# A change to a kernel

A Trainium2 kernel in raw Bass. Each change is traced through the code before it is run; then its result is given, and at the end why.

## The reference

~~~python
import numpy as np
import jax
import jax.numpy as jnp
def _softmax(x, axis=-1):
    return jax.nn.softmax(x, axis=axis)
def _gelu(x):
    return jax.nn.gelu(x, approximate=True)
def _silu(x):
    return jax.nn.silu(x)
def _sigmoid(x):
    return jax.nn.sigmoid(x)
def _layernorm(x, axis=-1, eps=1e-05):
    m = jnp.mean(x, axis=axis, keepdims=True)
    v = jnp.var(x, axis=axis, keepdims=True)
    return (x - m) / jnp.sqrt(v + eps)
def _scatter_add(tgt, idx, src, axis=0):
    return tgt.at[idx].add(src)
def _segment_sum(src, seg, n):
    return jax.ops.segment_sum(src, seg, n)
kernel_name = 'mk_adaln_d1_jaxref_r4_e3b618'
def setup_inputs(seed: int=0):
    np.random.seed(seed)
    _w = jnp.asarray
    def _L0_attn_setup():
        import jax, jax.numpy as jnp
        import numpy as np
        import math
        HIDDEN = 256
        key = jax.random.key(seed)
        kx, kq, kk, kv = jax.random.split(key, 4)
        B, S, H = (4, 1024, HIDDEN)
        scale = 1.0 / math.sqrt(H)
        x = jax.random.normal(kx, (B, S, H), dtype=jnp.float32)
        Wq = jax.random.normal(kq, (H, H), dtype=jnp.float32) * scale
        Wk = jax.random.normal(kk, (H, H), dtype=jnp.float32) * scale
        Wv = jax.random.normal(kv, (H, H), dtype=jnp.float32) * scale
        return {'x': x, 'Wq': Wq, 'Wk': Wk, 'Wv': Wv}
    _L0_attn_in = _L0_attn_setup()
    def _L0_ffn_setup():
        import jax, jax.numpy as jnp
        import numpy as np
        from jax import lax
        D = 256
        E = 8
        F = 1024
        TOP_K = 2
        key = jax.random.key(seed)
        ks = jax.random.split(key, 8)
        s = 0.02
        return {'x': jax.random.normal(ks[0], (4, 512, D), dtype=jnp.float32), 'gate_w': jax.random.normal(ks[1], (D, E), dtype=jnp.float32) * s, 'gate_b': jnp.zeros((E,), dtype=jnp.float32), 'w1': jax.random.normal(ks[2], (E, D, F), dtype=jnp.float32) * s, 'b1': jnp.zeros((E, F), dtype=jnp.float32), 'w2': jax.random.normal(ks[3], (E, F, D), dtype=jnp.float32) * s, 'b2': jnp.zeros((E, D), dtype=jnp.float32)}
    _L0_ffn_in = _L0_ffn_setup()
    _L0_c = _w((lambda *s: np.random.randn(*s).astype(np.float32) * 0.05)(8, 256))
    _L0_wmod = _w((lambda *s: np.random.randn(*s).astype(np.float32) * 0.05)(256, 6 * 256) * 256 ** (-0.5))
    _d = {'L0_attn_x': _L0_attn_in['x'], 'L0_attn_Wq': _L0_attn_in['Wq'], 'L0_attn_Wk': _L0_attn_in['Wk'], 'L0_attn_Wv': _L0_attn_in['Wv'], 'L0_ffn_gate_w': _L0_ffn_in['gate_w'], 'L0_ffn_gate_b': _L0_ffn_in['gate_b'], 'L0_ffn_w1': _L0_ffn_in['w1'], 'L0_ffn_b1': _L0_ffn_in['b1'], 'L0_ffn_w2': _L0_ffn_in['w2'], 'L0_ffn_b2': _L0_ffn_in['b2'], 'L0_c': _L0_c, 'L0_wmod': _L0_wmod}
    _x0 = _d['L0_attn_x']
    _d['L0_attn_x'] = jax.random.normal(jax.random.fold_in(jax.random.key(seed), 1), (8, 512, 256), dtype=_x0.dtype)
    del _x0
    return _d
def reference(L0_attn_x, L0_attn_Wq, L0_attn_Wk, L0_attn_Wv, L0_ffn_gate_w, L0_ffn_gate_b, L0_ffn_w1, L0_ffn_b1, L0_ffn_w2, L0_ffn_b2, L0_c, L0_wmod):
    def _L0_attn_ref(x, Wq, Wk, Wv):
        import jax, jax.numpy as jnp
        import numpy as np
        import math
        HIDDEN = 256
        B, S, H = x.shape
        q = jnp.einsum('bsh,oh->bso', x, Wq)
        k = jnp.einsum('bsh,oh->bso', x, Wk)
        v = jnp.einsum('bsh,oh->bso', x, Wv)
        scores = jnp.einsum('bqh,bkh->bqk', q, k) / jnp.sqrt(jnp.float32(H))
        causal = jnp.tril(jnp.ones((S, S), dtype=bool))
        scores = jnp.where(causal[None, :, :], scores, -jnp.inf)
        att = jax.nn.softmax(scores, axis=-1)
        return jnp.einsum('bqk,bkh->bqh', att, v)
    def _L0_ffn_ref(x, gate_w, gate_b, w1, b1, w2, b2):
        import jax, jax.numpy as jnp
        import numpy as np
        from jax import lax
        D = 256
        E = 8
        F = 1024
        TOP_K = 2
        B, S, _ = x.shape
        flat = x.reshape(-1, D)
        T = flat.shape[0]
        logits = flat @ gate_w + gate_b
        topv, topi = lax.top_k(logits, TOP_K)
        topw = jax.nn.softmax(topv.astype(jnp.float32), axis=-1).astype(x.dtype)
        routing = jnp.zeros_like(logits).at[jnp.arange(T)[:, None], topi].set(topw)
        def body(acc, params):
            W1e, b1e, W2e, b2e, we = params
            h = jax.nn.gelu(flat @ W1e + b1e, approximate=False)
            out = h @ W2e + b2e
            return (acc + out * we[:, None], None)
        init = jnp.zeros_like(flat)
        final, _ = lax.scan(body, init, (w1, b1, w2, b2, routing.T))
        return final.reshape(B, S, D)
    x = L0_attn_x
    mod = (_silu(L0_c) @ L0_wmod).reshape(L0_c.shape[0], 6, 1, -1)
    sa, ca, ga, sb, cb, gb = (mod[:, 0], mod[:, 1], mod[:, 2], mod[:, 3], mod[:, 4], mod[:, 5])
    ga = (2 * (ga >= 0) - 1) * jnp.maximum(jnp.abs(ga), 0.25)
    gb = (2 * (gb >= 0) - 1) * jnp.maximum(jnp.abs(gb), 0.25)
    h = _layernorm(x, axis=-1) * (1 + ca) + sa
    x = x + ga * _L0_attn_ref(h, L0_attn_Wq, L0_attn_Wk, L0_attn_Wv)
    h = _layernorm(x, axis=-1) * (1 + cb) + sb
    x = x + gb * _L0_ffn_ref(h, L0_ffn_gate_w, L0_ffn_gate_b, L0_ffn_w1, L0_ffn_b1, L0_ffn_w2, L0_ffn_b2)
    return x
_drawn_inputs = setup_inputs
def setup_inputs(seed=0):
    import zlib
    import numpy as np
    out = dict(_drawn_inputs(seed))
    spreads = {'L0_ffn_gate_b': (0.0, 0.49), 'L0_ffn_b1': (0.0, 0.8), 'L0_ffn_b2': (0.0, 0.45)}
    factors = {'L0_ffn_w1': 2.913, 'L0_ffn_w2': 2.717}
    for name, (base, spread) in spreads.items():
        noise = np.random.default_rng([zlib.crc32(name.encode()), seed]).standard_normal(out[name].shape)
        drawn = base * np.exp(spread * noise) if base else spread * noise
        out[name] = jnp.asarray(drawn.astype(out[name].dtype))
    for name, factor in factors.items():
        out[name] = (out[name] * factor).astype(out[name].dtype)
    return out
~~~

## The kernel

This version passes the check below. Parts that the changes do not touch are left out, as marked.

~~~python
from contextlib import ExitStack
import concourse.bass as bass
from concourse import mybir
from concourse.alu_op_type import AluOpType as ALU
F32 = mybir.dt.float32
F32R = mybir.dt.float32r
BF16 = mybir.dt.bfloat16
I32 = mybir.dt.int32
U32 = mybir.dt.uint32
ACT = mybir.ActivationFunctionType
AX = mybir.AxisListType
P = 128
B, S, D = 8, 512, 256
NB = S // P
KD = D // P
E, F = 8, 1024
KF = F // P
NT = B * S
TT = 256
TB = TT // P
CAP = NT + TT
TILES = 2 * NT // TT + E
GB, RW, ID, ROW = D, 2 * D, 2 * D + E, 2 * D + 2 * E
# ... lines 24 to 28 left out
class Batch:
    def __init__(self, val, half, pair):
        self.val, self.half, self.pair = val, half, pair
    def next(self):
        return Batch(self.val + 1, 1 - self.half, self.pair + self.half)
    def prev(self):
        return Batch(self.val - 1, 1 - self.half, self.pair - (1 - self.half))
def wait(eng, sem, count):
    if isinstance(count, int) and count <= 0:
        return
    eng.wait_ge(sem, count + 1)
def start(eng, *sems):
    for sem in sems:
        eng.sem_inc(sem, 1)
class Chain:
    def __init__(self, eng, sem, per, times):
        self.eng, self.sem, self.per, self.base, self.n = eng, sem, per, times * per, 0
    def so_far(self):
        return self.sem, self.base + self.n
    def step(self, ins):
        self.n += 1
        assert self.n <= self.per
        ins.then_inc(self.sem, 1)
    def done(self):
        wait(self.eng, *self.so_far())
# ... lines 54 to 63 left out
def there(b, more=0):
    return b is not None and not (isinstance(b.val, int) and b.val + more >= B)
# ... lines 66 to 71 left out
def layer(nc, x, Wq, Wk, Wv, gate_w, gate_b, w1, b1, w2, b2, c, wmod, out):
    ctx = ExitStack()
    with ctx:
# ... lines 75 to 78 left out
        lists = nc.dram_tensor("lists", [E * CAP, ROW], F32).ap()
# ... lines 80 to 99 left out
        def s1(name, shape, dt=F32):
            return sb(name, shape, dt, one)
# ... lines 102 to 118 left out
        gbias = s1("gbias", [P, NB, E])
# ... lines 120 to 128 left out
        xa = [s1(f"xa{n}", [P, NB, D]) for n in range(2)]
        xr = [s1(f"xr{n}", [P, NB, D]) for n in range(2)]
        mb = [s1(f"mb{n}", [P, 3, D]) for n in range(2)]
        mt = [s1(f"mt{n}", [P, 4]) for n in range(2)]
        xn = [s1(f"xn{n}", [P, NB, D]) for n in range(2)]
        st1 = s1("st1", [P, NB, 6])
        mv1 = s1("mv1", [P, NB, 2])
        ln1 = s1("ln1", [P, 4, NB])
        r1 = s1("r1", [P, NB])
        mean1 = s1("mean1", [P, NB])
        st2 = s1("st2", [P, NB, 6])
        mv2 = s1("mv2", [P, NB, 2])
        ln2 = s1("ln2", [P, 4, NB])
        r2 = s1("r2", [P, NB])
        hf = s1("hf", [P, KD, S])
        hh = [s1("hh0", [P, KD, S], F32R), batch1[0]]
# ... lines 145 to 156 left out
        rows = s1("rows", [P, 2 * NB, ROW])
        rows_i = rows[:, :, :].bitcast(I32)
# ... lines 159 to 166 left out
        before = s1("before", [P, NB + 1, E], BF16)
        dl = s1("dl", [P, NB])
        el = s1("el", [P, NB])
        wt = s1("wt", [P, 3, NB])
        ra = s1("ra", [P, NB, E])
        rb = s1("rb", [P, NB, E])
        pos = s1("pos", [P, NB, E])
        pt1 = s1("pt1", [P, 2, NB, E])
        slotf = s1("slotf", [P, 2, NB])
        slots = [s1(f"slots{n}", [P, 2, NB], I32) for n in range(2)]
        cnt = s1("cnt", [1, 4, E])
        cnti = s1("cnti", [1, 2, E], I32)
        unit = s1("unit", [1, E])
# ... lines 180 to 183 left out
        aux_i = aux[:, :, :].bitcast(I32)
# ... lines 185 to 192 left out
        ps = ctx.enter_context(nc.psum_tensor("ps", [P, 8, 512], F32))
        BANK_T, BANK_QA, BANK_QB, BANK_S, BANK_P, BANK_O = 0, 2, 3, 4, 6, 7
        BANK_H, BANK_Y, BANK_X, BANK_YT = 0, 4, 6, 7
        w_in = sem("w_in")
        consts = sem("consts")
        iotas = sem("iotas")
        setup_pe = sem("setup_pe")
        setup_act = sem("setup_act")
        setup_dve = sem("setup_dve")
        mod_out = sem("mod_out")
        xa_in = [sem(f"xa_in{n}") for n in range(2)]
        xr_in = [sem(f"xr_in{n}") for n in range(2)]
        mb_in = [sem(f"mb_in{n}") for n in range(2)]
        gb_in = [sem(f"gb_in{n}") for n in range(2)]
        x1_out = [sem(f"x1_out{n}") for n in range(2)]
        scattered = [sem(f"scattered{n}") for n in range(2)]
        rows_free = sem("rows_free")
        mt_ready = sem("mt_ready")
        l1a, l1b, l2a, l2b = sem("l1a"), sem("l1b"), sem("l2a"), sem("l2b")
        l1_act, l2_act = sem("l1_act"), sem("l2_act")
        xn_ready = sem("xn_ready")
        t_done = sem("t_done")
        h_full = sem("h_full")
        h_hi, h_lo = sem("h_hi"), sem("h_lo")
        q_done, q_hi, q_lo = sem("q_done"), sem("q_hi"), sem("q_lo")
        v_done, v_hi, v_lo = sem("v_done"), sem("v_hi"), sem("v_lo")
        s_done, neg_max, p_exp = sem("s_done"), sem("neg_max"), sem("p_exp")
        pt_done, pt_hi, pt_lo = sem("pt_done"), sem("pt_hi"), sem("pt_lo")
        o_done, r_inv, o_scaled = sem("o_done"), sem("r_inv"), sem("o_scaled")
        x1_ready = sem("x1_ready")
        h2_mid, h2_ready = sem("h2_mid"), sem("h2_ready")
        gt_done, g_full = sem("gt_done"), sem("g_full")
        lg_done, lg_read = sem("lg_done"), sem("lg_read")
        ra_s, rb_s, rc_s = sem("ra_s"), sem("rb_s"), sem("rc_s")
        el_done = sem("el_done")
        ps_done, ps_read = sem("ps_done"), sem("ps_read")
        cnt_done, tab_s = sem("cnt_done"), sem("tab_s")
# ... lines 230 to 233 left out
        w_hi, w_lo = sem("w_hi"), sem("w_lo")
# ... lines 235 to 237 left out
        x_hi, x_lo = sem("x_hi"), sem("x_lo")
        m1_done, g_act, g_hi, g_lo = sem("m1_done"), sem("g_act"), sem("g_hi"), sem("g_lo")
        m2_done, y_act, yt_done, y_sc = sem("m2_done"), sem("y_act"), sem("yt_done"), sem("y_sc")
        added = sem("added")
# ... lines 242 to 248 stand in the diff
            eng.wait_ge(over, 4)
        def tile_range(eng, e):
            def load(col, low, high):
                at = tab[0:1, col:col + 1] if isinstance(col, int) else tab[0:1, bass.ds(col, 1)]
                return eng.value_load(at, min_val=low, max_val=high)
            return load(e + 0, 0, TILES - 1), load(e + 1, 1, TILES), load(e + 9, 0, E * CAP)
        def wait_alone(eng, *waits):
            for sm, n in waits:
                (eng.wait_ge if any(sm is d for d in dma_sems) else lambda *w: wait(eng, *w))(sm, n)
            eng.sem_inc(passed, 1)
        @block.sync
        def _(sp):
            for dst, src in (
# ... lines 262 to 266 left out
                (gw[:, :, :], gate_w.rearrange("(j p) e -> p j e", p=P)),
                (rows80[0:E * KF, :], b1.rearrange("e (j p) -> (e j) p", p=P)),
# ... lines 269 to 275 stand in the diff
            def load_xa(b):
                sp.dma_start(xa[b.half][:, :, :], at(xb, b.val).rearrange("a p i d -> p (a i) d")) \
                  .then_inc(xa_in[b.half], 16)
            def load_stage(e):
                sp.dma_start(stage1[:, :, :], at(w1, e).rearrange("a (j p) f -> p (a j) f", p=P)).then_inc(st_in, 16)
                sp.dma_start(stage2[:, :, :], at(w2, e).rearrange("a (j p) d -> p (a j) d", p=P)).then_inc(st_in, 16)
            first = Batch(0, 0, 0)
            load_xa(first)
            load_xa(first.next())
            wait(sp, setup_dve, SETUP_MODS)
            sp.dma_start(modd, mods[:, :, :].rearrange("b m d -> b (m d)")).then_inc(mod_out, 16)
            load_stage(0)
            sp.wait_ge(mod_out, 16)
            def load_batch(b):
                sp.dma_start(xr[b.half][:, :, :], at(xb, b.val).rearrange("a p i d -> p (a i) d")) \
                  .then_inc(xr_in[b.half], 16)
                sp.dma_start(mb[b.half][:, :, :].rearrange("p m d -> p (m d)"),
                             at(modd, b.val)[:, 2 * D:5 * D].rearrange("a d -> (a d)").partition_broadcast(P)).then_inc(mb_in[b.half], 16)
            def load_gb(b):
                sp.dma_start(rows[:, b.half * NB:(b.half + 1) * NB, GB:GB + D],
                             at(modd, b.val)[:, 5 * D:6 * D].rearrange("a d -> (a d)").partition_broadcast(P)
                             .unsqueeze(1).to_broadcast([P, NB, D])).then_inc(gb_in[b.half], 16)
# ... lines 298 to 309 stand in the diff
                        sp.wait_ge(x1_out[g.half], 16 * (g.pair + 1))
                    load_batch(a)
                if b is not None:
# ... lines 313 to 327 stand in the diff
                  .then_inc(pad_out, 16)
            sp.wait_ge(pad_out, 16 * E)
            def load_xt(row):
                sp.dma_start(xt[:, :, :], lists[bass.ds(row, TT), 0:D].rearrange("(s p) d -> p s d", p=P)) \
                  .then_inc(xt_in, 16)
            def expert(e, half, later):
                lo, hi, base = tile_range(sp, e)
                with sp.Fori(lo, hi) as g:
                    row = nc.s_assert_within(sp.snap(g * TT + base), 0, E * CAP - TT,
                                             skip_runtime_bounds_check_because="a list's tiles lie within it")
                    wait(sp, x_done, g)
                    load_xt(row)
                if later == 2:
                    wait(sp, w_lo, 2 * e + 4)
                    load_stage(e + 2)
            over_experts(sp, expert)
            total = sp.value_load(tab[0:1, E:E + 1], min_val=E, max_val=TILES)
            wait(sp, x_done, total)
# ... lines 346 to 354 stand in the diff
            pool.memset(trib[:, :], 0.0).then_inc(consts, 1)
            pool.memset(onesb[:, :], 1.0).then_inc(consts, 1)
            pool.wait_ge(consts, 5)
            pool.affine_select(out=ident[:, :], in_=ident[:, :], compare_op=ALU.not_equal, fill=1.0,
                               base=0, pattern=[[-1, P]], channel_multiplier=1).then_inc(consts, 1)
            pool.affine_select(out=identb[:, :], in_=identb[:, :], compare_op=ALU.not_equal, fill=1.0,
                               base=0, pattern=[[-1, P]], channel_multiplier=1).then_inc(consts, 1)
            pool.affine_select(out=maskb[:, :], in_=maskb[:, :], compare_op=ALU.is_ge, fill=MASKED,
                               base=0, pattern=[[-1, P]], channel_multiplier=1).then_inc(consts, 1)
            pool.affine_select(out=trib[:, :], in_=trib[:, :], compare_op=ALU.is_ge, fill=1.0,
                               base=0, pattern=[[-1, P]], channel_multiplier=1).then_inc(consts, 1)
            pool.iota(iota8[:, :, :], [[0, NB], [1, E]], base=0, channel_multiplier=0,
                      allow_small_or_imprecise_dtypes=True).then_inc(iotas, 1)
            pool.iota(ecap[:, :, :], [[0, NB], [1, E]], base=0, channel_multiplier=0,
# ... lines 369 to 375 stand in the diff
            def split_rest(e, half):
                wait(pool, w_hi, 2 * (e + 1))
                pool.tensor_tensor(w1l[half][:, :, :], stage1[:, :, :], w1h[half][:, :, :].bitcast(F32),
# ... lines 379 to 392 stand in the diff
            def residual(b, i):
                wait(pool, o_scaled, NB * b.val + i + 1)
                if i == 0:
# ... lines 396 to 431 stand in the diff
            pool.wait_ge(pad_out, 16 * E)
            for half in range(2):
                pool.wait_ge(x1_out[half], 16 * (B // 2))
            def add_rows(g):
                wait_alone(pool, (y_sc, 2 * g + 2))
                for s in range(TB):
                    pool.indirect_dma_start(
# ... lines 439 to 442 left out
                pool.sem_inc(y_free, 1)
            def expert(e, half, later):
                lo, hi, base = tile_range(pool, e)
# ... lines 446 to 448 left out
                with pool.Fori(lo, hi) as g:
# ... lines 450 to 452 left out
                    pool.dma_start(aux[:, :, :], lists[bass.ds(row, TT), D:ROW]
                                   .rearrange("(s p) d -> p s d", p=P)).then_inc(aux_in, 16)
            over_experts(pool, expert)
            total = pool.value_load(tab[0:1, E:E + 1], min_val=E, max_val=TILES)
# ... lines 457 to 463 stand in the diff
            def seed(b, sem_in, per, buf, sem_out):
                wait(act, sem_in, per * (b.val + 1))
# ... lines 466 to 478 stand in the diff
                wait(act, pt_done, NB * b.val + i - 1)
                act.activation(pr[i % 2][:, 0:(i + 1) * P], ps[:, BANK_S + i % 2, 0:(i + 1) * P], ACT.Exp,
                               bias=nmax[:, i:i + 1], accum_out=rsum[:, i:i + 1]).then_inc(p_exp, 1)
            def probs_hi(b, i):
                wait(act, pt_done, NB * b.val + i + 1)
                wait(act, o_done, NB * b.val + i - 1)
                act.activation(pth[i % 2][:, 0:i + 1, :],
                               ps[:, BANK_P, 0:(i + 1) * P].rearrange("p (j q) -> p j q", q=P),
                               ACT.Copy).then_inc(pt_hi, 1)
            def queries_hi(b, m):
                wait(act, q_done, KD * b.val + m + 1)
                wait(act, s_done, NB * (b.val - 1))
                act.activation(qh[b.half][:, m, :], ps[:, BANK_QA + m, :], ACT.Copy).then_inc(q_hi, 1)
            def values_hi(b, p):
                wait(act, v_done, 2 * b.val + p + 1)
                wait(act, o_done, NB * (b.val - 1))
                act.activation(vh[b.half][:, 2 * p:2 * p + 2, :],
                               ps[:, BANK_QA + p, :].rearrange("p (i d) -> p i d", i=2), ACT.Copy).then_inc(v_hi, 1)
            def h2T(b):
                wait(act, gt_done, b.val + 1)
                wait(act, lg_done, b.val)
                for j in range(KD):
                    act.activation(h2f[:, j, :], ps[:, BANK_T + j, :], ACT.Copy).then_inc(g_full, 1)
            def exp_gap(b):
                wait(act, ra_s, RA * (b.val + 1))
                wait(act, rb_s, RB * b.val)
                act.activation(el[:, :], dl[:, :], ACT.Exp).then_inc(el_done, 1)
# ... lines 506 to 543 stand in the diff
            act.preload_act_table_set("gelu_and_others")
            wait(act, el_done, B)
            act.sem_inc(over, 1)
            phase_over(act)
            def tokens_hi(n):
                wait(act, x_done, n)
                act.activation(xth[:, :, :], ps[:, BANK_X, :].rearrange("p (j t) -> p j t", j=KD), ACT.Copy) \
                   .then_inc(x_hi, 1)
            tokens_hi(1)
            def expert(e, half, later):
                lo, hi, base = tile_range(act, e)
                wait(act, b_cur, e + 1)
                with act.Fori(lo, hi) as g:
                    for j in range(KF):
                        wait(act, m1_done, KF * g + j + 1)
                        act.activation(gf[:, j, :], ps[:, BANK_H + j % 4, 0:TT], ACT.Gelu,
                                       bias=bcur[half][:, j:j + 1]).then_inc(g_act, 1)
# ... lines 561 to 563 left out
                    for j in range(KD):
                        act.activation(yT[:, j, :], ps[:, BANK_Y + j, 0:TT], ACT.Identity,
                                       bias=bcur[half][:, KF + j:KF + j + 1]).then_inc(y_act, 1)
# ... lines 567 to 573 stand in the diff
            dve.wait_ge(consts, 9)
            dve.wait_ge(setup_pe, 1)
            ch.step(dve.tensor_copy(cT[:, :, :], ps[:, 0, 0:KD * B].rearrange("p (j b) -> p j b", j=KD)))
            dve.wait_ge(setup_act, 1)
            ch.step(dve.tensor_scalar(ecT[:, :, :], ecT[:, :, :], 1.0, None, ALU.add))
            ch.done()
# ... lines 580 to 609 left out
            ch.done()
            ch.step(dve.tensor_tensor(wvl[:, :, :], wv_ps, wvh[:, :, :].bitcast(F32), ALU.subtract))
            ch.step(dve.tensor_copy(biasT[:, :], ps[:, 0, 16:16 + E * (KF + KD)]))
            ch.step(dve.memset(before[:, NB, :], 0.0))
# ... lines 614 to 622 stand in the diff
                                  ALU.add).then_inc(b_cur, 1)
# ... lines 624 to 634 left out
            def refine(ln, r, chain):
                chain.step(dve.tensor_tensor(ln[:, 3, :], ln[:, 2, :], ln[:, 2, :], ALU.mult))
                chain.done()
                chain.step(dve.scalar_tensor_tensor(ln[:, 3, :], ln[:, 3, :], -0.5, ln[:, 0, :], ALU.mult, ALU.mult))
                chain.done()
                chain.step(dve.scalar_tensor_tensor(r[:, :], ln[:, 3, :], 1.5, ln[:, 2, :], ALU.add, ALU.mult))
            def norm1_a(b):
                wait(dve, xn_ready, NB * b.val)
                dve.wait_ge(xa_in[b.half], 16 * (b.pair + 1))
# ... lines 644 to 658 stand in the diff
                                  ALU.subtract).then_inc(q_lo, 1)
            def values_lo(b, p):
                wait(dve, v_hi, 2 * b.val + p + 1)
                dve.tensor_tensor(vl[b.half][:, 2 * p:2 * p + 2, :],
                                  ps[:, BANK_QA + p, :].rearrange("p (i d) -> p i d", i=2),
                                  vh[b.half][:, 2 * p:2 * p + 2, :].bitcast(F32), ALU.subtract).then_inc(v_lo, 1)
            def row_max(b, i):
                wait(dve, s_done, NB * b.val + i + 1)
                dve.tensor_reduce(nmax[:, i:i + 1], ps[:, BANK_S + i % 2, 0:(i + 1) * P], AX.X, ALU.max,
                                  negate=True).then_inc(neg_max, 1)
            def probs_lo(b, i):
                wait(dve, pt_hi, NB * b.val + i + 1)
                dve.tensor_tensor(ptl[i % 2][:, 0:i + 1, :],
                                  ps[:, BANK_P, 0:(i + 1) * P].rearrange("p (j q) -> p j q", q=P),
                                  pth[i % 2][:, 0:i + 1, :].bitcast(F32), ALU.subtract).then_inc(pt_lo, 1)
            def scale_out(b, i):
                wait(dve, o_done, NB * b.val + i + 1)
                if i == 0:
                    dve.wait_ge(mb_in[b.half], 16 * (b.pair + 1))
                dve.reciprocal(rinv[:, i:i + 1], rsum[:, i:i + 1]).then_inc(r_inv, 1)
                wait(dve, r_inv, NB * b.val + i + 1)
                wait(dve, x1_ready, NB * (b.val - 1) + i + 1)
                dve.scalar_tensor_tensor(ob[:, i, :], ps[:, BANK_O, (i % 2) * D:(i % 2 + 1) * D], rinv[:, i:i + 1],
                                         mb[b.half][:, 0, :], ALU.mult, ALU.mult).then_inc(o_scaled, 1)
# ... lines 683 to 742 left out
            def route_c(b):
                chain = Chain(dve, rc_s, RC, b.val)
                wait(dve, ps_done, b.val + 1)
                dve.tensor_tensor(pos[:, :, :], ps[:, BANK_QA, 0:NB * E].rearrange("p (i e) -> p i e", e=E),
                                  ecap[:, :, :], ALU.add).then_inc(ps_read, 1)
                wait(dve, ps_read, b.val + 1)
                chain.step(dve.tensor_tensor(pt1[:, 0, :, :], pos[:, :, :], o1[:, :, :], ALU.mult))
                chain.step(dve.tensor_tensor(pt1[:, 1, :, :], pos[:, :, :], o2[:, :, :], ALU.mult))
                chain.done()
                chain.step(dve.tensor_reduce(slotf[:, :, :], pt1[:, :, :, :], AX.X, ALU.add))
                chain.done()
                chain.step(dve.tensor_copy(slots[b.half][:, :, :], slotf[:, :, :]))
                ids = rows_i[:, b.half * NB:(b.half + 1) * NB, ID]
                chain.step(dve.tensor_scalar(ids, ids, float(2 * S), None, ALU.add))
            def iteration(k, a, b, g):
                more = there(a, 1)
                if k is None:
# ... lines 760 to 802 stand in the diff
                    route_a(g)
# ... lines 804 to 810 stand in the diff
                    route_c(g)
            over_batches(dve, iteration)
            tc = Chain(dve, tab_s, N_TAB, 0)
            dve.wait_ge(cnt_done, 1)
            tc.step(dve.tensor_copy(cnt[:, 0, :], ps[0:1, BANK_S, 0:E]))
            tc.done()
# ... lines 817 to 853 left out
            def expert(e, half, later):
                lo, hi, base = tile_range(dve, e)
# ... lines 856 to 875 left out
        def _(pe):
            start(pe, t_done, q_done, v_done, s_done, pt_done, o_done, gt_done, lg_done, ps_done, x_done,
                      m1_done, m2_done, yt_done)
            def three(out_, wh, wl, xh, xl, start, stop):
                pe.matmul(out_, wh, xh, start=start, stop=False)
# ... lines 881 to 887 stand in the diff
            pe.transpose(ps[:, 0, 16:16 + rb80], rows80[:, :], ident[0:rb80, 0:rb80]).then_inc(setup_pe, 1)
            wait(pe, setup_dve, SETUP_SILU)
            for n in range(3):
                for j in range(KD):
                    mm = pe.matmul(ps[0:B, 3 + n, :], cT[:, j, :], wmod_s[:, j, n * 512:(n + 1) * 512],
# ... lines 893 to 909 left out
            def tokens_T(b):
                wait(pe, xn_ready, NB * (b.val + 1))
                wait(pe, g_full, KD * (b.val - 2))
                for i in range(NB):
                    for j in range(KD):
                        mm = pe.transpose(ps[:, BANK_T + j, i * P:(i + 1) * P],
                                          xn[b.half][:, i, j * P:(j + 1) * P], ident[:, :])
                mm.then_inc(t_done, 1)
            def queries(b, m):
                wait(pe, h_lo, b.val + 1)
                if m == 0:
                    wait(pe, ps_read, b.val - 2)
                    wait(pe, v_lo, 2 * b.val - 1)
                else:
                    wait(pe, v_lo, 2 * b.val)
                    wait(pe, lg_read, b.val - 2)
                for j in range(KD):
                    mm = three(ps[:, BANK_QA + m, :], mh[:, j, m * P:(m + 1) * P], ml[:, j, m * P:(m + 1) * P],
                               hh[b.half][:, j, :], hl[b.half][:, j, :], j == 0, j == KD - 1)
                mm.then_inc(q_done, 1)
# ... lines 930 to 943 left out
            def scores(b, i):
                if i == 0:
                    wait(pe, q_lo, KD * (b.val + 1))
                wait(pe, p_exp, NB * b.val + i - 1)
                n = max(2, i + 1) * P
                tok = slice(i * P, (i + 1) * P)
                bank = ps[:, BANK_S + i % 2, :]
                for j in range(KD):
                    q_hi_, q_lo_ = qh[b.half][:, j, tok], ql[b.half][:, j, tok]
                    pe.matmul(bank[:, 0:n], q_hi_, hh[b.half][:, j, 0:n], start=(j == 0), stop=False)
                    if j == 0:
                        pe.matmul(bank[:, tok], identb[:, :], maskb[:, :], start=False, stop=False)
                    pe.matmul(bank[:, 0:n], q_hi_, hl[b.half][:, j, 0:n], start=False, stop=False)
                    mm = pe.matmul(bank[:, 0:n], q_lo_, hh[b.half][:, j, 0:n], start=False, stop=(j == KD - 1))
                mm.then_inc(s_done, 1)
            def probs_T(b, i):
                wait(pe, p_exp, NB * b.val + i + 1)
                wait(pe, pt_lo, NB * b.val + i)
                for j in range(i + 1):
                    mm = pe.transpose(ps[:, BANK_P, j * P:(j + 1) * P], pr[i % 2][:, j * P:(j + 1) * P], ident[:, :])
                mm.then_inc(pt_done, 1)
            def attend(b, i):
                wait(pe, pt_lo, NB * b.val + i + 1)
                if i == 0:
                    wait(pe, v_lo, 2 * (b.val + 1))
                wait(pe, o_scaled, NB * b.val + i)
                o = ps[:, BANK_O, (i % 2) * D:(i % 2 + 1) * D]
                for j in range(i + 1):
                    pe.matmul(o, pth[i % 2][:, j, :], vh[b.half][:, j, :], start=(j == 0), stop=False)
                    pe.matmul(o, pth[i % 2][:, j, :], vl[b.half][:, j, :], start=False, stop=False)
                    mm = pe.matmul(o, ptl[i % 2][:, j, :], vh[b.half][:, j, :], start=False, stop=(j == i))
                mm.then_inc(o_done, 1)
# ... lines 976 to 993 left out
            def places(b):
                wait(pe, ra_s, RA * (b.val + 1))
                n = b.val + 3
                wait(pe, v_lo, 2 * (min(n, B) if isinstance(n, int) else n) - 1)
# ... lines 998 to 1001 left out
            def iteration(k, a, b, g):
                if k is None:
                    tokens_T(a)
                    for m in range(KD):
                        queries(a, m)
# ... lines 1007 to 1031 stand in the diff
                    logits(g)
# ... lines 1033 to 1039 stand in the diff
            over_batches(pe, iteration)
            pe.matmul(ps[:, BANK_S, 0:E], onesb[:, :], before[:, NB, :], start=True, stop=True).then_inc(cnt_done, 1)
            pe.wait_ge(cnt_done, 1)
            pe.sem_inc(over, 1)
# ... lines 1044 to 1051 left out
            def result_T(g):
                wait(pe, y_act, KD * g)
# ... lines 1054 to 1078 left out
            def expert(e, half, later):
                lo, hi, base = tile_range(pe, e)
                wait_alone(pe, (w_lo, 2 * e + 2))
# ... lines 1082 to 1092 left out
            total = pe.value_load(tab[0:1, E:E + 1], min_val=E, max_val=TILES)
            result_T(total)
# ... lines 1095 to 1102 stand in the diff
    import numpy as np
    import concourse.bacc as bacc
# ... lines 1105 to 1115 left out
~~~

## The check

Each version is built for the chip and then run in the instruction-level simulator with its race detector on. The run must end, and the outputs must be finite and agree with the reference within bounds. A version can fail by a data race, a semaphore race, a deadlock, NaN or inf, wrong values, a read of memory that it has not written, or a refusal by the build. The simulator fills memory that was never written with NaN and refuses most reads of bytes that still belong to an earlier tile.

## Change 1, to the kernel above

~~~diff
--- before.py
+++ after.py
@@ -242,7 +242,7 @@
         y_free = sem("y_free")
         dma_sems = [*xa_in, *xr_in, *mb_in, *gb_in, *x1_out, *scattered, added, aux_in, xt_in, st_in]
         clear = sem("clear")
-        L1A, L1B, L2A, L2B, RA, RB, RC = 9, 3, 9, 3, 18, 6, 5
+        L1A, L1B, L2A, L2B, RA, RB, RC = 9, 4, 9, 3, 18, 6, 5
         N_TAB = 10
         block = ctx.enter_context(nc.Block())
         def phase_over(eng):
@@ -269,7 +269,7 @@
                 (rows80[E * KF:E * (KF + KD), :], b2.rearrange("e (j p) -> (e j) p", p=P)),
             ):
                 sp.dma_start(dst, src).then_inc(w_in, 16)
-            for i in range(2, NB):
+            for i in range(NB):
                 sp.dma_start(gbias[:, i, :], gate_b.partition_broadcast(P)).then_inc(w_in, 16)
             def at(ap, v):
                 return ap[bass.ds(v, 1)]
@@ -298,12 +298,16 @@
             def iteration(k, a, b, g):
                 if k is None:
                     load_batch(a)
+                    load_gb(a.next())
                     wait(sp, xn_ready, NB)
                     load_xa(a.next().next())
                     return
                 if there(k, 3):
                     wait(sp, xn_ready, NB * (k.val + 2))
                     load_xa(k.next().next().next())
+                if g is not None:
+                    wait(sp, rows_free, g.val)
+                    load_gb(g)
                 if a is not None:
                     if g is not None:
                         wait(sp, h2_ready, NB * (g.val + 1))
@@ -313,15 +317,13 @@
                     wait(sp, x1_ready, NB * (b.val + 1))
                     sp.dma_start(at(outb, b.val).rearrange("a p i d -> p (a i) d"), xr[b.half][:, :, :]) \
                       .then_inc(x1_out[b.half], 16)
-                    wait(sp, rows_free, b.val)
-                    load_gb(b)
             over_batches(sp, iteration)
             wait(sp, w_lo, 2)
             load_stage(1)
             phase_over(sp)
             for half in range(2):
                 sp.wait_ge(x1_out[half], 16 * (B // 2))
-                sp.wait_ge(scattered[half], SCATTERED(B // 2 - 1))
+                sp.wait_ge(scattered[half], 16 * 2 * NB * (B // 2 + half))
             with sp.Fori(0, E) as e:
                 end = sp.value_load(tab[0:1, bass.ds(e + 17, 1)], min_val=0, max_val=E * CAP - TT)
                 sp.dma_start(lists[bass.ds(end, TT), :].rearrange("(s p) c -> p s c", p=P), pad[:, :, :]) \
@@ -346,9 +348,7 @@
             load_xt(0)
         @block.gpsimd
         def _(pool):
-            start(pool, xn_ready, h_lo, x1_ready, w_lo, rows_free, y_free)
-            for n in range(2):
-                pool.dma_start(gbias[:, n, :], gate_b.partition_broadcast(P)).then_inc(scattered[n], 16)
+            start(pool, h_lo, x1_ready, w_lo, rows_free, y_free)
             pool.memset(ident[:, :], 0.0).then_inc(consts, 1)
             pool.memset(maskb[:, :], 0.0).then_inc(consts, 1)
             pool.memset(identb[:, :], 0.0).then_inc(consts, 1)
@@ -369,7 +369,9 @@
                       allow_small_or_imprecise_dtypes=True).then_inc(iotas, 1)
             pool.memset(rows[:, :, RW:ROW], 0.0).then_inc(iotas, 1)
             pool.memset(pad[:, :, :], 0.0).then_inc(iotas, 1)
-            pool.wait_ge(iotas, 4)
+            pool.memset(rows[:, NB:2 * NB, 0:D], 0.0).then_inc(iotas, 1)
+            pool.memset(slots[1][:, :, :], E * CAP).then_inc(iotas, 1)
+            pool.wait_ge(iotas, 6)
             pool.iota(rows_i[:, :, ID], [[P, 2 * NB]], base=-2 * S, channel_multiplier=1).then_inc(iotas, 1)
             pool.iota(pad[:, :, :].bitcast(I32)[:, :, ID], [[0, TB]], base=FAR, channel_multiplier=0).then_inc(iotas, 1)
             pool.tensor_scalar(ecap[:, :, :], ecap[:, :, :], float(CAP), 0.0, ALU.mult, ALU.add).then_inc(iotas, 1)
@@ -379,14 +381,9 @@
                                    ALU.subtract).then_inc(w_lo, 1)
                 pool.tensor_tensor(w2l[half][:, :, :], stage2[:, :, :], w2h[half][:, :, :].bitcast(F32),
                                    ALU.subtract).then_inc(w_lo, 1)
-            def normalise(b):
-                wait_alone(pool, (l1b, L1B * (b.val + 1)), (xa_in[b.half], 16 * (b.pair + 1)),
-                           (t_done, b.val - 1))
-                for i in range(NB):
-                    pool.tensor_scalar(xn[b.half][:, i, :], xa[b.half][:, i, :], mv1[:, i, 0:1], r1[:, i:i + 1],
-                                       ALU.subtract, ALU.mult).then_inc(xn_ready, 1)
             def hT_rest(b):
-                wait(pool, h_hi, b.val + 1)
+                wait(pool, h_hi, KD * (b.val + 1))
+                wait(pool, h_full, KD * (b.val + 1))
                 wait(pool, s_done, NB * (b.val - 1))
                 pool.tensor_tensor(hl[b.half][:, :, :], hf[:, :, :], hh[b.half][:, :, :].bitcast(F32),
                                    ALU.subtract).then_inc(h_lo, 1)
@@ -396,36 +393,43 @@
                     pool.wait_ge(xr_in[b.half], 16 * (b.pair + 1))
                 pool.tensor_tensor(xr[b.half][:, i, :], xr[b.half][:, i, :], ob[:, i, :], ALU.add) \
                     .then_inc(x1_ready, 1)
-            def scatter(b):
+            def scatter_begin(b):
                 wait_alone(pool, (rc_s, RC * (b.val + 1)), (rb_s, RB * (b.val + 1)),
-                           (h2_ready, NB * (b.val + 1)), (gb_in[b.half], 16 * (b.pair + 1)))
-                last = b.prev()
-                wait_alone(pool, (scattered[last.half], SCATTERED(last.pair)))
-                pool.sem_inc(rows_free, 1)
-                for i in range(NB):
-                    for pick in range(2):
-                        pool.indirect_dma_start(
-                            lists, bass.IndirectOffsetOnAxis(ap=slots[b.half][:, pick, i:i + 1], axis=0),
-                            rows[:, b.half * NB + i, :], None).then_inc(scattered[b.half], 16)
+                           (h2_ready, NB * (b.val + 1)))
+                wait_alone(pool, (gb_in[b.half], 16 * (b.pair + 1 + b.half)))
+            def scatter(b, i):
+                for pick in range(2):
+                    pool.indirect_dma_start(
+                        lists, bass.IndirectOffsetOnAxis(ap=slots[b.half][:, pick, i:i + 1], axis=0),
+                        rows[:, b.half * NB + i, :], None, bounds_check=E * CAP - 1, oob_is_err=False) \
+                        .then_inc(scattered[b.half], 16)
             def iteration(k, a, b, g):
                 if k is None:
-                    normalise(a)
                     hT_rest(a)
-                    normalise(a.next())
                     split_rest(0, 0)
                     return
+                gone = g.prev() if g is not None else None
+                if gone is not None:
+                    scatter_begin(gone)
+                    scatter(gone, 0)
+                    scatter(gone, 1)
                 if a is not None:
                     hT_rest(a)
                 for i in range(NB):
                     if b is not None:
                         residual(b, i)
-                    if i == 1 and there(a, 1):
-                        normalise(a.next())
-                if g is not None:
-                    scatter(g)
+                    if gone is not None and i < 2:
+                        scatter(gone, 2 + i)
+                if gone is not None:
+                    wait_alone(pool, (scattered[gone.half], 16 * 2 * NB * (gone.pair + 1 + gone.half)))
+                    pool.sem_inc(rows_free, 1)
             over_batches(pool, iteration)
+            last = Batch(B - 1, (B - 1) % 2, (B - 1) // 2)
+            scatter_begin(last)
+            for i in range(NB):
+                scatter(last, i)
             for half in range(2):
-                pool.wait_ge(scattered[half], SCATTERED(B // 2 - 1))
+                pool.wait_ge(scattered[half], 16 * 2 * NB * (B // 2 + half))
             pool.engine_nop().then_inc(over, 1)
             phase_over(pool)
             pool.wait_ge(clear, 5)
@@ -457,7 +461,7 @@
             add_rows(total)
         @block.scalar
         def _(act):
-            start(act, h_full, q_hi, v_hi, p_exp, pt_hi, g_full, el_done, l1_act, l2_act, x_hi, g_act, y_act)
+            start(act, xn_ready, h_hi, h_full, q_hi, v_hi, p_exp, pt_hi, g_full, el_done, l1_act, l2_act, x_hi, g_act, y_act)
             act.preload_act_table_set("natural_log_exp_and_others")
             wait(act, setup_dve, 1)
             act.activation(ecT[:, :, :], cT[:, :, :], ACT.Exp, scale=-1.0).then_inc(setup_act, 1)
@@ -466,13 +470,23 @@
                 act.activation(buf[:, 1, :], buf[:, 0, :], ACT.Ln, bias=0.0).then_inc(sem_out, 1)
                 wait(act, sem_out, 2 * b.val + 1)
                 act.activation(buf[:, 2, :], buf[:, 1, :], ACT.Exp, scale=-0.5).then_inc(sem_out, 1)
+            def normalise(b):
+                wait(act, l1b, L1B * (b.val + 1))
+                act.wait_ge(xa_in[b.half], 16 * (b.pair + 1))
+                wait(act, t_done, b.val - 1)
+                for i in range(NB):
+                    act.activation(xn[b.half][:, i, :], xa[b.half][:, i, :], ACT.Identity,
+                                   bias=mean1[:, i:i + 1], scale=r1[:, i:i + 1]).then_inc(xn_ready, 1)
             def hT(b):
                 wait(act, mt_ready, b.val + 1)
                 wait(act, t_done, b.val + 1)
                 wait(act, h_lo, b.val)
+                wait(act, s_done, NB * (b.val - 1))
                 for j in range(KD):
-                    act.activation(hf[:, j, :], ps[:, BANK_T + j, :], ACT.Identity,
-                                   bias=mt[b.half][:, j:j + 1], scale=mt[b.half][:, KD + j:KD + j + 1]) \
+                    sa, ca = mt[b.half][:, j:j + 1], mt[b.half][:, KD + j:KD + j + 1]
+                    act.activation(hh[b.half][:, j, :], ps[:, BANK_T + j, :], ACT.Identity, bias=sa, scale=ca) \
+                       .then_inc(h_hi, 1)
+                    act.activation(hf[:, j, :], ps[:, BANK_T + j, :], ACT.Identity, bias=sa, scale=ca) \
                        .then_inc(h_full, 1)
             def exps(b, i):
                 wait(act, neg_max, NB * b.val + i + 1)
@@ -506,38 +520,44 @@
             def iteration(k, a, b, g):
                 if k is None:
                     seed(a, l1a, L1A, ln1, l1_act)
+                    normalise(a)
+                    seed(a.next(), l1a, L1A, ln1, l1_act)
                     hT(a)
+                    normalise(a.next())
                     for m in range(KD):
                         queries_hi(a, m)
                     for p in range(2):
                         values_hi(a, p)
-                    seed(a.next(), l1a, L1A, ln1, l1_act)
                     return
-                if g is not None:
-                    seed(g, l2a, L2A, ln2, l2_act)
-                if a is not None:
-                    hT(a)
                 if b is not None:
                     exps(b, 0)
                     exps(b, 1)
                     probs_hi(b, 0)
+                if g is not None:
+                    seed(g, l2a, L2A, ln2, l2_act)
+                if a is not None:
+                    hT(a)
+                if b is not None:
                     exps(b, 2)
                     probs_hi(b, 1)
+                    exps(b, 3)
                 if a is not None:
                     queries_hi(a, 0)
-                    queries_hi(a, 1)
-                    if there(a, 1):
-                        seed(a.next(), l1a, L1A, ln1, l1_act)
+                if b is not None:
+                    probs_hi(b, 2)
+                if there(a, 1):
+                    seed(a.next(), l1a, L1A, ln1, l1_act)
                 if g is not None:
                     h2T(g)
-                if b is not None:
-                    exps(b, 3)
-                    probs_hi(b, 2)
+                if a is not None:
+                    queries_hi(a, 1)
+                if there(a, 1):
+                    normalise(a.next())
+                if b is not None:
+                    probs_hi(b, 3)
                 if a is not None:
                     values_hi(a, 0)
                     values_hi(a, 1)
-                if b is not None:
-                    probs_hi(b, 3)
                 if g is not None:
                     exp_gap(g)
             over_batches(act, iteration)
@@ -567,7 +587,7 @@
             over_experts(act, expert)
         @block.vector
         def _(dve):
-            start(dve, setup_dve, tab_s, mt_ready, l1a, l1b, l2a, l2b, h_hi, q_lo, v_lo, neg_max, pt_lo, r_inv, o_scaled,
+            start(dve, setup_dve, tab_s, mt_ready, l1a, l1b, l2a, l2b, q_lo, v_lo, neg_max, pt_lo, r_inv, o_scaled,
                        h2_mid, h2_ready, lg_read, ra_s, rb_s, rc_s, ps_read, w_hi, b_cur, w_cur, x_lo, g_hi,
                        g_lo, y_sc)
             ch = Chain(dve, setup_dve, 64, 0)
@@ -614,9 +634,7 @@
             ch.step(dve.memset(unit[:, :], 1.0))
             ch.done()
             assert ch.n == SETUP_ALL, ch.n
-            dve.wait_ge(iotas, 7)
-            for n in range(2):
-                dve.wait_ge(scattered[n], 16)
+            dve.wait_ge(iotas, 9)
             def prepare(e, half):
                 dve.tensor_scalar(bcur[half][:, 0:KF], biasT[:, bass.ds(e * KF, KF)], 0.0, None, ALU.add)
                 dve.tensor_scalar(bcur[half][:, KF:KF + KD], biasT[:, bass.ds(e * KD + E * KF, KD)], 0.0, None,
@@ -644,15 +662,14 @@
                 spread(b, xa, st1, mv1, ln1, Chain(dve, l1a, L1A, b.val))
             def norm1_b(b):
                 wait(dve, l1_act, 2 * b.val + 2)
-                refine(ln1, r1, Chain(dve, l1b, L1B, b.val))
+                chain = Chain(dve, l1b, L1B, b.val)
+                refine(ln1, r1, chain)
+                chain.done()
+                chain.step(dve.scalar_tensor_tensor(mean1[:, :], mv1[:, :, 0], -1.0, r1[:, :], ALU.mult, ALU.mult))
             def mod_columns(b):
                 wait(dve, h_full, KD * (b.val - 1))
                 src = modT[:, :, b.val:b.val + 1] if isinstance(b.val, int) else modT[:, :, bass.ds(b.val, 1)]
                 dve.tensor_scalar(mt[b.half][:, :].unsqueeze(2), src, 0.0, None, ALU.add).then_inc(mt_ready, 1)
-            def hT_hi(b):
-                wait(dve, h_full, KD * (b.val + 1))
-                wait(dve, s_done, NB * (b.val - 1))
-                dve.tensor_copy(hh[b.half][:, :, :], hf[:, :, :]).then_inc(h_hi, 1)
             def queries_lo(b, m):
                 wait(dve, q_hi, KD * b.val + m + 1)
                 dve.tensor_tensor(ql[b.half][:, m, :], ps[:, BANK_QA + m, :], qh[b.half][:, m, :].bitcast(F32),
@@ -760,43 +777,44 @@
                     norm1_a(a)
                     mod_columns(a)
                     norm1_b(a)
-                    hT_hi(a)
+                    norm1_a(a.next())
+                    norm1_b(a.next())
                     for m in range(KD):
                         queries_lo(a, m)
                     for p in range(2):
                         values_lo(a, p)
-                    norm1_a(a.next())
-                    norm1_b(a.next())
                     prepare(0, 0)
                     return
+                if a is not None:
+                    mod_columns(a)
+                if b is not None:
+                    row_max(b, 0)
+                    row_max(b, 1)
                 if g is not None:
                     norm2_a(g)
-                if a is not None:
-                    mod_columns(a)
-                if b is not None:
-                    row_max(b, 0)
-                    row_max(b, 1)
-                if a is not None:
-                    hT_hi(a)
+                if b is not None:
+                    probs_lo(b, 0)
+                    row_max(b, 2)
+                    probs_lo(b, 1)
+                    scale_out(b, 0)
                 if g is not None:
                     norm2_b(g)
                 if b is not None:
-                    probs_lo(b, 0)
-                    scale_out(b, 0)
-                    row_max(b, 2)
-                    probs_lo(b, 1)
+                    row_max(b, 3)
                     scale_out(b, 1)
                 if more:
                     norm1_a(a.next())
                 if a is not None:
                     queries_lo(a, 0)
-                    queries_lo(a, 1)
+                if b is not None:
+                    probs_lo(b, 2)
                 if more:
                     norm1_b(a.next())
-                if b is not None:
-                    row_max(b, 3)
-                    probs_lo(b, 2)
+                if a is not None:
+                    queries_lo(a, 1)
+                if b is not None:
                     scale_out(b, 2)
+                    probs_lo(b, 3)
                 if a is not None:
                     values_lo(a, 0)
                 if g is not None:
@@ -804,7 +822,6 @@
                 if a is not None:
                     values_lo(a, 1)
                 if b is not None:
-                    probs_lo(b, 3)
                     scale_out(b, 3)
                 if g is not None:
                     route_b(g)
@@ -881,7 +898,7 @@
                 pe.matmul(out_, wh, xl, start=False, stop=False)
                 return pe.matmul(out_, wl, xh, start=False, stop=stop)
             pe.wait_ge(consts, 9)
-            pe.wait_ge(w_in, 16 * (8 + NB - 2))
+            pe.wait_ge(w_in, 16 * (8 + NB))
             for j in range(KD):
                 pe.transpose(ps[:, 0, j * B:(j + 1) * B], c_s[:, j * P:(j + 1) * P], ident[0:B, 0:B])
             rb80 = E * (KF + KD)
@@ -1007,25 +1024,29 @@
                     for p in range(2):
                         values(a, p)
                     return
-                if a is not None:
-                    tokens_T(a)
                 if b is not None:
                     scores(b, 0)
                     scores(b, 1)
+                if a is not None:
+                    tokens_T(a)
+                if b is not None:
                     probs_T(b, 0)
-                    attend(b, 0)
                     scores(b, 2)
                     probs_T(b, 1)
+                    attend(b, 0)
+                    scores(b, 3)
                     attend(b, 1)
                 if a is not None:
                     queries(a, 0)
-                    queries(a, 1)
+                if b is not None:
+                    probs_T(b, 2)
                 if g is not None:
                     h2_T(g)
-                if b is not None:
-                    scores(b, 3)
-                    probs_T(b, 2)
+                if a is not None:
+                    queries(a, 1)
+                if b is not None:
                     attend(b, 2)
+                    probs_T(b, 3)
                 if a is not None:
                     values(a, 0)
                 if g is not None:
@@ -1033,7 +1054,6 @@
                 if a is not None:
                     values(a, 1)
                 if b is not None:
-                    probs_T(b, 3)
                     attend(b, 3)
                 if g is not None:
                     places(g)
@@ -1095,8 +1115,6 @@
 SETUP_SILU = 4
 SETUP_MODS = SETUP_SILU + 3 + 8
 SETUP_ALL = SETUP_MODS + 8
-def SCATTERED(pair):
-    return 16 + 16 * 2 * NB * (pair + 1)
 _INS = ["L0_attn_x", "L0_attn_Wq", "L0_attn_Wk", "L0_attn_Wv", "L0_ffn_gate_w", "L0_ffn_gate_b",
         "L0_ffn_w1", "L0_ffn_b1", "L0_ffn_w2", "L0_ffn_b2", "L0_c", "L0_wmod"]
 def kernel(**inputs):
~~~

### Trace

1. Hunks in order.
   - `L1B` goes 3 to 4. All NB `gbias` loads are now on sp, on `w_in`.
   - sp: `load_gb(a.next())` in the prologue, `load_gb(g)` in place of `load_gb(b)`; `scattered` targets change.
   - pool: the `gbias` DMAs go; `rows[:, NB:2*NB, 0:D]` and `slots[1]` are memset; `iotas` has two more increments; `normalise` goes; `hT_rest` waits change; `scatter` is split and delayed one batch, with `bounds_check`.
   - act: starts `xn_ready` and `h_hi`, takes `normalise`, writes `hh` and `hf` from BANK_T, new order.
   - dve: `iotas` wait 9, `mean1` step, `hT_hi` gone, new order.
   - pe: `w_in` count 16*(8+NB), new order. `SCATTERED` goes.

2. Constants. `refine` makes three steps and `mean1` a fourth, so the `assert self.n <= self.per` holds with 4. Pool's `iotas`: iota8, ecap, rows, pad, rows half 1, slots are 6, then rows_i, pad iota and ecap scaling are 7, 8, 9; dve waits for 9. `w_in`: 8 loads plus 4, which is pe's 16*12. `over_batches` is not printed; the arguments imply k, a=k+1, b=k, g=k-1, with a prologue for batch 0.

3. First delayed scatter. For g=0, `g.prev()` is val -1, half 1, pair -1. A `wait` for count 0 here is met by the increment that dve's `start` makes. `gb_in[1]` is awaited at 16*(-1+1+1)=16, supplied by the prologue's `load_gb(a.next())`. Indices in `slots[1]` are 8*4352=34816, one above `bounds_check` 34815, so with `oob_is_err=False` no row is written. `scattered[1]` reaches 128, the target 128*(-1+1+1).
   Are all bytes it reads written? Columns 0:D by the memset, GB:GB+D by the load, RW:ROW by memset and iota. The iota of ID comes after pool's wait for 6; what orders it before the DMA? Pool's `hT_rest(0)` waits `h_hi`, act raised that after `mt_ready`, and dve raised that after `iotas` 9. Ordered.

4. Later counts. Batch 0: `gb_in[0]` 16, `scattered[0]` 128. Batch 1: 32 and 128*(0+1+1)=256. Batch 7, pair 3: `gb_in[1]` 16*5=80, which is the prologue load plus batches 1, 3, 5, 7. The last targets are 512 and 640, matching four real groups and four plus the empty one. Eight DMAs share one semaphore, but every wait is for the whole group's total and the next group starts only after it, so no partial count satisfies it.

5. Could `load_gb` or dve overwrite rows still being scattered? Before, `rows_free` reached g+1 once batch g-1's scatters had landed. Now at the end of pool's trip g it waits for `gone`=g-1 and increments: g+1 again, same meaning. `load_gb(1)` waits for 1, which is the empty scatter finished. The dve wait protecting `rows` and `slots` lies in left-out lines 683 to 742; a count of `rows_free` there keeps its meaning. At the last trip, g=7 needs 7, given by trip g=6.
   Any circle? Pool's trip g begins with `rc_s` and `h2_ready` of g-1 and `gb_in` of g-1, all produced a trip earlier. None.

6. `normalise` on act. It computes x*r1 + mean1, with mean1 = -mean*r1, matching (x-mean)*r1 to fp32 rounding; the Trainium skill's ScalarE page gives func(scale*in+bias) with `[128,1]` operands. Act waits `l1b` 4*(b+1), after mean1's step. Does dve overwrite r1, mean1 or mv1 early? `norm1_a(b)` waits `xn_ready` NB*b, meaning the earlier normalise finished. xn reuse: `t_done` b-1 covers `tokens_T(b-2)`. xa reuse: sp's `load_xa(k+3)` waits NB*(k+2), covering k+1 in the same half.
   Prologue: dve norm1(0), act normalise(0), dve norm1_a(1) released at 4, act seed(1), then hT(0). No circle.

7. `hT` on act. `hh` and `hf` are both written from bank T. WAR on hh: `s_done` NB*(b-1) means scores of b-2 are done, and queries and values of b-2 precede those on pe. hf: `h_lo` b. Pool waits both `h_hi` and `h_full` to KD*(b+1), then makes hl; pe's `queries` waits `h_lo`. mt reuse: `mod_columns` waits `h_full`, incremented by the later of each pair on act's FIFO. `hh[1]` aliases `batch1[0]`, whose definition is left out; its first write follows `t_done` 2 and `mt_ready` 2, after pe and dve setup.

8. New orders, middle trip.
   - pe: scores 0, 1 need `q_lo` and the previous trip's `p_exp`; tokens_T(a) needs `xn_ready` from act's previous trip. Bank T is free of hT(a-1), since queries(a-1) passed `h_lo`.
   - act: exps 0, 1 follow row_max 0, 1; probs_hi(0) follows probs_T(0); seed(g) follows norm2_a, which dve runs before probs_lo(0); hT(a) has mt_ready and t_done.
   - scores 2 needs exps 0; row_max 2 precedes probs_lo 1 on dve, so exps 2 then probs_hi 1 proceed. probs_T 1 needs probs_lo 0. attend 0 releases scale_out 0; scores 3 needs exps 1, not scale_out.
   - norm2_b needs act's earlier seed, then row_max 3 and exps 3.
   - attend 1 needs scale_out 0; queries(a,0) needs pool's hT_rest, behind only past-trip waits.

9. Second half. act queries_hi 0, then probs_hi 2 after probs_T 2, which pe issues after queries 0. dve queries_lo 0, probs_lo 2; act seed needs norm1_a, earlier on dve. h2T needs h2_T, which follows queries(a,0), so hT's bank T reads are past. pe queries 1, act queries_hi 1, dve norm1_b before queries_lo 1; act's normalise then gets `l1b`. attend 2 has probs_lo 2 and scale_out 1; probs_hi 3 has o_done of attend 1. values 0, logits, values 1 keep their order, so hidden QB waits are unaffected. route_a precedes values_lo 1. attend 3 has scale_out 2. No circle found.

10. PSUM conflicts. Bank P: probs_T(i) waits probs_lo(i-1). Bank O: attend(i) waits scale_out(i-1). Banks S: scores 2 and 3 wait exps 0 and 1, and row_max precedes exps through `neg_max`. QA: queries(a,0) waits `ps_read` of batch a-3=g-1 and `v_lo` 2a-1. No two engines overlap.

11. Removed waits. dve's wait on `scattered` 16 protected gbias; now pe's `w_in` wait followed by dve's `setup_pe` wait covers it. pr: exps(i) waits pt_done of i-2. rsum: exps(b,0) follows row_max(b,0), behind scale_out(b-1,3) on dve. rows memset 0:D and load GB:GB+D are disjoint.

12. Nothing printed leads to a fault. The riskiest new access is the empty scatter from `rows` half 1, closed by the memsets, `gb_in[1]` 16 and the `rows_free` increment after `scattered[1]` 128. The remaining doubt is the hidden lines of norm2 and `batch1`. The forecast is a pass.

Verdict before the run: it passes the check (chance of passing: 81 in 100).

### Result

The version produced NaN or inf.

~~~text
NonfiniteError: rows has 128 nan elements, 0.1893939393939394%
~~~

## Trying a fix

The message counts 128 NaN elements in `rows`; 128 is 0.18939% of 67584 = P * ROW, so one scatter source `rows[:, b.half * NB + i, :]` has one bad column. That is ID. The iota with `base=-2 * S` gives half 1 the integers -512 to -1, whose bits are float32 NaN. Formerly `route_c` always added 2 * S before a scatter. The change's empty group, `scatter_begin(gone)` and `scatter(gone, 0)` with `gone` at -1, reads half 1 before `route_c` of batch 1. `bounds_check` drops the writes, not the read. A repair must supply non-negative starting ids and still yield 512 to 1023 for batch 1. Starting at NT - 2 * S and subtracting NT on the first advance does so, keeping the uniform delayed trip and needing no new buffer.

~~~diff
--- before.py
+++ after.py
@@ -243,5 +243,5 @@
         dma_sems = [*xa_in, *xr_in, *mb_in, *gb_in, *x1_out, *scattered, added, aux_in, xt_in, st_in]
         clear = sem("clear")
-        L1A, L1B, L2A, L2B, RA, RB, RC = 9, 4, 9, 3, 18, 6, 5
+        L1A, L1B, L2A, L2B, RA, RB, RC = 9, 4, 9, 3, 18, 6, 6
         N_TAB = 10
         block = ctx.enter_context(nc.Block())
@@ -373,5 +373,5 @@
             pool.memset(slots[1][:, :, :], E * CAP).then_inc(iotas, 1)
             pool.wait_ge(iotas, 6)
-            pool.iota(rows_i[:, :, ID], [[P, 2 * NB]], base=-2 * S, channel_multiplier=1).then_inc(iotas, 1)
+            pool.iota(rows_i[:, :, ID], [[P, 2 * NB]], base=NT - 2 * S, channel_multiplier=1).then_inc(iotas, 1)
             pool.iota(pad[:, :, :].bitcast(I32)[:, :, ID], [[0, TB]], base=FAR, channel_multiplier=0).then_inc(iotas, 1)
             pool.tensor_scalar(ecap[:, :, :], ecap[:, :, :], float(CAP), 0.0, ALU.mult, ALU.add).then_inc(iotas, 1)
@@ -771,5 +771,8 @@
                 chain.step(dve.tensor_copy(slots[b.half][:, :, :], slotf[:, :, :]))
                 ids = rows_i[:, b.half * NB:(b.half + 1) * NB, ID]
-                chain.step(dve.tensor_scalar(ids, ids, float(2 * S), None, ALU.add))
+                chain.done()
+                chain.step(dve.tensor_scalar(slotf[:, 0, :], ids, float(NT - 2 * S), float(-NT), ALU.is_ge, ALU.mult))
+                chain.done()
+                chain.step(dve.scalar_tensor_tensor(ids, ids, float(2 * S), slotf[:, 0, :], ALU.add, ALU.add))
             def iteration(k, a, b, g):
                 more = there(a, 1)
~~~

Initial ids become 3072 to 4095, finite as float32 bits. The first advance of each half adds 1024 - 4096, giving 0 to 511 and 512 to 1023; later ones add 1024, since an old id reaches 3072 only in the last two batches. `slotf` is free after its copy is awaited, and `RC` of 6 matches six steps. The risks are mixed int32 and float32 operands, and a second fault hidden behind the empty scatter. Chance of passing: 77 in 100.

The patched version passed the check.

The pass confirms the arithmetic and both `chain.done()` waits together. It only quiets the check: the empty group's writes are meant to be dropped and real ids are unchanged; no chip ran the patched version. It gives up a shorter `route_c`. "A repair must supply non-negative starting ids" is too narrow: finite bits suffice, and a version that left out the empty scatter would not read the starting ids as float32 at all. "an old id reaches 3072 only in the last two batches" is wrong: after each half's first advance, old ids end at 3071.

## Why change 1 failed

The deciding rule is that the check judges the values a transfer reads, even when `bounds_check=E * CAP - 1` with `oob_is_err=False` drops every row it would write. Before the change, `rc_s` protected the column: it showed that `route_c` had raised that half.

By the code only the checker objects: later scatters carry the same ids in both versions. The drop on a chip is not run.

The trace in hindsight. Step 3 reached the right access and asked of its data only whether it was written, and in order: "Are all bytes it reads written?" It answered "RW:ROW by memset and iota" and proved the order, but never evaluated the iota. `base=-2 * S` is printed, S is 512 and half 1 begins at block NB = 4, so a negative start follows at once, and `rows` is an F32 tile merely viewed as `I32` through `rows_i`.

For the empty batch the `rc_s` wait is for `RC * 0` and is met by the increment that dve's `start` makes. Step 3 relied on such waits being met without asking what the skipped `route_c` would have done to the data.

Step 12 named this scatter as the riskiest new access and closed it with writes and semaphores alone. Its "Nothing printed leads to a fault" is false, since the iota and the empty scatter are both printed. The counts recheck: 34816, 34815, `scattered[1]` at 128, and the nine `iotas` all hold.

To carry over. When a change adds a dummy first trip and some of its waits are met at once, work out the values its transfer reads as well as whether they are written. An integer field in a float32 tile that is still negative can be a NaN to the checker, even when the destination rows are meant to be discarded.
